# A change to a kernel

A Trainium2 kernel in Tile for eight cores. Each change is traced through the code before it is run; then its result is given, and at the end why.

## The inputs

From the reference program:

~~~python
kernel_name = 'mk_audio_tower_d1_tok_audfeat1024_r4_1b0c00'
~~~

The reference program's inputs, by name, type and shape, before any split over the cores:

~~~text
x: bfloat16 [16, 375, 256]
L0_tok_W: bfloat16 [256, 768]
L0_tok_b: bfloat16 [256]
L0_attn_Wi: bfloat16 [768, 256]
L0_attn_conv_w: bfloat16 [384, 1, 4]
L0_attn_conv_b: bfloat16 [384]
L0_attn_Wg: bfloat16 [768, 384]
L0_attn_bg: bfloat16 [768]
L0_attn_forget_base: bfloat16 [384]
L0_attn_Wo: bfloat16 [256, 384]
L0_ffn_w1: bfloat16 [1024, 256]
L0_ffn_b1: bfloat16 [1024]
L0_ffn_w2: bfloat16 [256, 1024]
L0_ffn_b2: bfloat16 [256]
~~~

## The kernel

This version passes the check below.

~~~python
from concourse import mybir, bass
from concourse.masks import make_identity
from concourse.replica_groups import get_cc_xor_peer_info
A = mybir.ActivationFunctionType
O = mybir.AluOpType
BF = mybir.dt.bfloat16
F = mybir.dt.float32
U16 = mybir.dt.uint16
ET = mybir.EngineType
NT = 369
TP = 123
def input_shard_spec():
    return {"x": (("core_a", "core_b", "hbm"), None, None)}
def kernel(tc, ins, outs):
    nc = tc.nc
    act, dve, pool, pe, sp = nc.scalar, nc.vector, nc.gpsimd, nc.tensor, nc.sync
    x = ins["x"][:, :, :].rearrange("b t f -> (b t) f")
    out_view = outs[0][:, :, :].rearrange("(r b) (j p) f -> b j p r f", r=8, p=TP)
    with (
        tc.tile_pool(name="p", bufs=1) as p,
        tc.tile_pool(name="w", bufs=4) as wk,
        tc.tile_pool(name="ps", bufs=1, space=bass.MemoryType.PSUM) as ps_pool,
        tc.manual_schedule(),
    ):
        warm = p.tile([128, 256], BF, name="warm")
        dve.memset(warm[:], 0.0)
        ident = p.tile([128, 128], BF, name="ident")
        make_identity(nc, ident[:])
        xT = [p.tile([128, 2, 384], BF, name=f"xT{b}") for b in range(2)]
        xoff = [0, 9]
        WT = p.tile([128, 6, 256], BF, name="WT")
        WiT = p.tile([128, 2, 768], BF, name="WiT")
        WgT = p.tile([128, 3, 768], BF, name="WgT")
        WoT = p.tile([128, 3, 256], BF, name="WoT")
        w1T = p.tile([128, 2, 1024], BF, name="w1T")
        w2T = p.tile([128, 8, 256], BF, name="w2T")
        sp.dma_start_transpose(xT[0][:], x[0:384, :])
        sp.dma_start_transpose(WT[:], ins["L0_tok_W"][:, :])
        rows = p.tile([20, 128], BF, name="rows")
        sp.dma_start(out=rows[14:20, :], in_=ins["L0_attn_bg"][:].rearrange("(c p) -> c p", p=128))
        sp.dma_start_transpose(xT[1][:], x[366:750, :])
        sp.dma_start_transpose(WiT[:], ins["L0_attn_Wi"][:, :])
        sp.dma_start_transpose(WgT[:], ins["L0_attn_Wg"][:, :])
        cw = p.tile([128, 3, 4], BF, name="cw")
        act.dma_start(out=cw[:], in_=ins["L0_attn_conv_w"][:, :, :].rearrange("(c p) o k -> p c (o k)", p=128))
        act.dma_start(out=rows[3:6, :], in_=ins["L0_attn_forget_base"][:].rearrange("(c p) -> c p", p=128))
        act.dma_start(out=rows[0:3, :], in_=ins["L0_attn_conv_b"][:].rearrange("(c p) -> c p", p=128))
        act.dma_start(out=rows[6:14, :], in_=ins["L0_ffn_b1"][:].rearrange("(c p) -> c p", p=128))
        tokb = p.tile([128, 256], BF, name="tokb")
        pool.memset(tokb[:], 0.0)
        act.dma_start(out=tokb[0:1], in_=ins["L0_tok_b"][:].unsqueeze(0))
        act.preload_act_table_set("natural_log_exp_and_others")
        bgr = p.tile([128, 768], BF, name="bgr")
        pool.memset(bgr[:], 0.0)
        b2bc = p.tile([128, 256], BF, name="b2bc")
        sp.dma_start(out=bgr[0:1], in_=ins["L0_attn_bg"][:].unsqueeze(0))
        sp.dma_start_transpose(w1T[:], ins["L0_ffn_w1"][:, :])
        sp.dma_start_transpose(w2T[:], ins["L0_ffn_w2"][:, :])
        sp.dma_start_transpose(WoT[:], ins["L0_attn_Wo"][:, :])
        sp.dma_start(out=b2bc[:], in_=ins["L0_ffn_b2"][:].partition_broadcast(128))
        ones = p.tile([128, NT], BF, name="ones")
        dve.memset(ones[:], 1.0)
        mhalf3 = p.tile([128, 3], F, name="mhalf3")
        dve.memset(mhalf3[:], -0.5)
        mhalf = p.tile([128, 1], F, name="mhalf")
        dve.memset(mhalf[:], -0.5)
        c1 = p.tile([128, 1], F, name="c1")
        dve.memset(c1[:], 1.0 + 1e-6)
        one = p.tile([128, 1], F, name="one")
        dve.memset(one[:], 1.0)
        o256 = p.tile([128, 128], BF, name="o256")
        dve.memset(o256[:], 1.0 / 256)
        o1024 = p.tile([128, 128], BF, name="o1024")
        dve.memset(o1024[:], 1.0 / 1024)
        gu = [p.tile([128, 3, 372], BF, name=f"gu{b}") for b in range(2)]
        for b in range(2):
            pool.memset(gu[b][:, :, 0:3], 0.0)
        h1 = [p.tile([TP, 3, 256], BF, name=f"h1_{b}") for b in range(2)]
        h2 = [p.tile([TP, 3, 256], BF, name=f"h2_{b}") for b in range(2)]
        hb = [p.tile([TP, 3, 256], F, name=f"hb_{b}") for b in range(2)]
        mine = [p.tile([TP, 3, 256], BF, name=f"mine_{b}") for b in range(2)]
        every = [[p.tile([TP, 8, 256], BF, name=f"every_{b}{j}") for j in range(3)] for b in range(2)]
        hn1T = [p.tile([128, 2, NT], BF, name=f"hn1T_{b}") for b in range(2)]
        hn2T = [p.tile([128, 2, NT], BF, name=f"hn2T_{b}") for b in range(2)]
        gg = [p.tile([128, 3, NT], BF, name=f"gg_{b}") for b in range(2)]
        uu = [p.tile([128, 3, NT], BF, name=f"uu_{b}") for b in range(2)]
        th = [p.tile([128, 3, NT], F, name=f"th_{b}") for b in range(2)]
        si = [p.tile([128, 3, NT], BF, name=f"si_{b}") for b in range(2)]
        al = [p.tile([128, 3, NT], F, name=f"al_{b}") for b in range(2)]
        a2 = [p.tile([128, 3, NT], F, name=f"a2_{b}") for b in range(2)]
        be = [p.tile([128, 3, NT], BF, name=f"be_{b}") for b in range(2)]
        xt = [p.tile([128, 3, NT], BF, name=f"xt_{b}") for b in range(2)]
        hs = [p.tile([128, 3, NT], BF, name=f"hs_{b}") for b in range(2)]
        y = [p.tile([128, 3, NT], BF, name=f"y_{b}") for b in range(2)]
        g1 = [p.tile([128, 8, NT], BF, name=f"g1_{b}") for b in range(2)]
        w1s = p.tile([128, 2, 1024], BF, name="w1s")
        w1a = p.tile([128, 2, 1024], BF, name="w1a")
        w2s = p.tile([128, 8, 256], BF, name="w2s")
        w2a = p.tile([128, 8, 256], BF, name="w2a")
        al1 = p.tile([128, 2, 512], BF, name="al1")
        al2 = p.tile([128, 256], BF, name="al2")
        cwf = p.tile([128, 3, 4], F, name="cwf")
        diag = p.tile([128, 12, 128], BF, name="diag")
        cols = p.tile([128, 20], F, name="cols")
        convb, fb, b1c = cols[:, 0:3], cols[:, 3:6], cols[:, 6:14]
        bgh = p.tile([128, 6], F, name="bgh")
        nabs = p.tile([128, 3], F, name="nabs")
        sps = p.tile([128, 3], F, name="sps")
        spl = p.tile([128, 3], F, name="spl")
        kk = p.tile([128, 3], F, name="kk")
        psum = ps_pool.tile([128, 8, 512], F, name="psum")
        ring = {"banks": [4, 5, 6, 7], "n": 0}
        def tm():
            bank = ring["banks"][ring["n"] % len(ring["banks"])]
            ring["n"] += 1
            return psum[:, bank]
        def set_ring(*banks):
            ring["banks"], ring["n"] = banks, 0
        class LN:
            mv = None
            def __init__(self, dst, res):
                self.dst = dst
                self.res = res
                self.h = tm()[0:TP, 0:256]
            def copy(self):
                act.copy(out=self.res, in_=self.h)
            def st1(self):
                self.st = wk.tile([TP, 6], F, name="st")
                dve.bn_stats(out=self.st[:], in_=self.h)
            def st2(self):
                if self.mv is None:
                    self.mv = wk.tile([TP, 2], F, name="mv")
                dve.bn_aggr(out=self.mv[:], in_=self.st[:])
            def st3(self):
                self.rs = wk.tile([TP, 1], F, name="rs")
                dve.tensor_scalar(out=self.rs[:], in0=self.mv[:, 1:2], scalar1=1e-5, scalar2=None, op0=O.add)
                pool.tensor_tensor(out=self.rs[:], in0=self.rs[:], in1=mhalf[0:TP], op=O.pow)
            def stats(self):
                self.st1()
                self.st2()
                self.st3()
            def norm(self, src=None):
                self.hn = wk.tile([TP, 256], BF, name="hn")
                dve.tensor_scalar(out=self.hn[:], in0=self.res if src is None else src, scalar1=self.mv[:, 0:1], scalar2=self.rs[:], op0=O.subtract, op1=O.mult)
            def transpose(self):
                self.pt = tm().bitcast(BF)[:, 0:248].rearrange("p (k t) -> p k t", k=2)[:, :, 0:TP]
                for k in range(2):
                    pe.transpose(self.pt[:, k], self.hn[:, 128 * k:128 * (k + 1)], ident[0:TP, 0:TP])
            def evac(self, eng=None):
                if eng is act:
                    act.copy(out=self.dst, in_=self.pt)
                else:
                    dve.tensor_copy(out=self.dst, in_=self.pt)
        def rstd(ts):
            n = len(ts)
            mv, rs = ts[0].mv3, ts[0].rs3
            j = ts[0].j
            dve.tensor_scalar(out=rs[:, j:j + n], in0=mv[:, j:j + n, 1], scalar1=1e-5, scalar2=None, op0=O.add)
            pool.tensor_tensor(out=rs[:, j:j + n], in0=rs[:, j:j + n], in1=mhalf3[0:TP, 0:n], op=O.pow)
        def share(ts):
            mv3 = wk.tile([TP, 3, 2], F, name="mv3")
            rs3 = wk.tile([TP, 3], F, name="rs3")
            for j, t in enumerate(ts):
                t.j, t.mv3, t.rs3 = j, mv3, rs3
                t.mv, t.rs = mv3[:, j], rs3[:, j:j + 1]
        def stats2(ta, tb):
            ta.st1()
            tb.st1()
            ta.st2()
            tb.st2()
            ta.st3()
            tb.st3()
        def tok(b, j):
            t = LN(hn1T[b][:, :, TP * j:TP * (j + 1)], h1[b][:, j])
            for o in range(3):
                for k in range(2):
                    s = xoff[b] + 3 * o + TP * j
                    pe.matmul(t.h, xT[b][:, k, s:s + TP], WT[:, 2 * o + k, :], start=(o == 0 and k == 0), stop=False)
            pe.matmul(t.h, ones[:, 0:TP], tokb[:], start=False, stop=True)
            return t
        def warmup(n, bank=None):
            pw = tm() if bank is None else psum[:, bank]
            for _ in range(n):
                pe.matmul(pw[:, 0:256], warm[:, 0:128], warm[:], start=True, stop=True)
        def fm(bank, *parts):
            for i, mm in enumerate(parts):
                for n, (l, r) in enumerate(mm):
                    pe.matmul(psum[:, bank + i, 0:NT], l, r, start=(n == 0), stop=(n == len(mm) - 1))
            return psum[:, bank:bank + len(parts), 0:NT]
        def mm_wi(b, c):
            return [(WiT[:, k, 128 * c:128 * (c + 1)], hn1T[b][:, k]) for k in range(2)]
        def mm_conv(b, c):
            return [(diag[:, 4 * c + k], gu[b][:, c, k:k + NT]) for k in range(4)]
        def mm_wg(b, c):
            bias = [] if b == 0 else [(bgr[:, 128 * c:128 * (c + 1)], ones[:])]
            return bias + [(WgT[:, k, 128 * c:128 * (c + 1)], uu[b][:, k]) for k in range(3)]
        def uu_evac(b, c, ps):
            dve.tensor_scalar(out=uu[b][:, c], in0=ps, scalar1=convb[:, c:c + 1], scalar2=None, op0=O.add)
        def uu_evac_act(b, c, ps):
            act.activation(out=uu[b][:, c], in_=ps, func=A.Identity, bias=convb[:, c:c + 1])
        def tanh(b, c, ps, bias=None):
            dst = th[b][:, c] if c < 3 else si[b][:, c - 3]
            if bias is None:
                act.activation(out=dst, in_=ps, func=A.Tanh, scale=0.5)
            else:
                act.activation(out=dst, in_=ps, func=A.Tanh, scale=0.5, bias=bias)
        def tanh2(b, c, ps):
            dst = th[b][:, c:c + 2] if c < 3 else si[b][:, c - 3:c - 1]
            act.activation(out=dst, in_=ps, func=A.Tanh, scale=0.5)
        def gated_u1(b):
            dve.tensor_scalar(out=si[b][:], in0=si[b][:], scalar1=1.0, scalar2=None, op0=O.add)
        def gated_u2(b):
            dve.tensor_tensor(out=si[b][:], in0=si[b][:], in1=uu[b][:], op=O.mult)
        def alpha(b, c):
            act.activation(out=al[b][:, c], in_=th[b][:, c], func=A.Exp, scale=kk[:, c:c + 1], bias=kk[:, c:c + 1])
        def alpha2(b, c, eng=pool):
            eng.tensor_tensor(out=a2[b][:, c], in0=al[b][:, c], in1=al[b][:, c], op=O.mult)
        def beta(b, c0, c1_):
            act.activation(out=be[b][:, c0:c1_], in_=a2[b][:, c0:c1_], func=A.Sqrt, scale=-1.0, bias=c1[:])
        def make_xt(b, c0, c1_):
            dve.tensor_tensor(out=xt[b][:, c0:c1_], in0=be[b][:, c0:c1_], in1=si[b][:, c0:c1_], op=O.mult)
        def scan(b, c):
            dve.tensor_tensor_scan(out=hs[b][:, c], data0=al[b][:, c], data1=xt[b][:, c], initial=0.0, op0=O.mult, op1=O.add)
        def gate(b, c, eng=dve):
            eng.tensor_tensor(out=y[b][:, c], in0=gg[b][:, c], in1=hs[b][:, c], op=O.mult)
        def wo(b, j, t=None, cs=range(3)):
            if t is None:
                t = LN(hn2T[b][:, :, TP * j:TP * (j + 1)], h2[b][:, j])
                pe.matmul(t.h, ident[0:TP, 0:TP], h1[b][:, j], start=True, stop=False)
                t.mm = None
            for c in cs:
                t.mm = pe.matmul(t.h, y[b][:, c, TP * j:TP * (j + 1)], WoT[:, c, :], start=False, stop=(c == 2))
            return t
        def ffn1(b, t0_, t1_, cs=range(8), banks=(0, 1, 2, 3)):
            n = t1_ - t0_
            for c in cs:
                ps = psum[:, banks[c % len(banks)], 0:n]
                for k in range(2):
                    pe.matmul(ps, w1s[:, k, 128 * c:128 * (c + 1)], hn2T[b][:, k, t0_:t1_], start=(k == 0), stop=(k == 1))
                act.activation(out=g1[b][:, c, t0_:t1_], in_=ps, func=A.Gelu, bias=b1c[:, c:c + 1])
        def add_b2(b, j):
            pool.tensor_tensor(out=hb[b][:, j], in0=h2[b][:, j], in1=b2bc[0:TP], op=O.add)
        def ffn2(b, j, ps, cs=range(8)):
            ps = ps[0:TP, 0:256]
            for c in cs:
                pe.matmul(ps, g1[b][:, c, TP * j:TP * (j + 1)], w2s[:, c], start=(c == 0), stop=(c == 7))
            if 7 in cs:
                return finish(b, j, ps)
        def ffn2_pair(b, j, bank, cs, end=True):
            for c in cs:
                for i in range(2):
                    pe.matmul(bank[0:TP, 256 * i:256 * i + 256], g1[b][:, c, TP * (j + i):TP * (j + i + 1)], w2s[:, c], start=(c == 0 and i == 0), stop=(c == 7 and i == 1))
            if end and 7 in cs:
                return [finish(b, j + i, bank[0:TP, 256 * i:256 * i + 256]) for i in range(2)]
        def finish(b, j, ps):
            return dve.tensor_tensor(out=mine[b][:, j], in0=ps, in1=hb[b][:, j], op=O.add)
        def sign1(dst, src):
            dve.tensor_scalar(out=dst, in0=src, scalar1=-(2.0 ** -126), scalar2=2.0 ** -126, op0=O.max, op1=O.min)
        def sign2(dst):
            dve.tensor_scalar(out=dst, in0=dst, scalar1=2.0 ** 126, scalar2=None, op0=O.mult)
        def magnitude(dst, src):
            dve.tensor_scalar(out=dst.bitcast(U16), in0=src.bitcast(U16), scalar1=0x7FFF, scalar2=None, op0=O.bitwise_and)
        def scale_w1(k, i):
            pool.tensor_tensor(out=w1s[:, k, 512 * i:512 * (i + 1)], in0=w1s[:, k, 512 * i:512 * (i + 1)], in1=al1[:, i], op=O.mult)
        def scale_w2(q):
            pool.tensor_tensor(out=w2s[:, 2 * q:2 * q + 2], in0=w2s[:, 2 * q:2 * q + 2], in1=al2[:].unsqueeze(1).to_broadcast([128, 2, 256]), op=O.mult)
        warmup(18)
        dve.tensor_copy(out=cwf[:], in_=cw[:])
        for n in range(12):
            dve.tensor_scalar(out=diag[:, n], in0=ident[:], scalar1=cwf[:, n // 4, n % 4:n % 4 + 1], scalar2=None, op0=O.mult)
        t0 = [tok(0, 0)]
        pcol = psum[:, 0].bitcast(BF)[:, 0:20]
        pe.transpose(pcol, rows[:], ident[0:20, 0:20])
        dve.tensor_copy(out=cols[:], in_=pcol)
        dve.scalar_tensor_tensor(out=nabs[:], in0=fb, scalar=-1.0, in1=fb, op0=O.mult, op1=O.min)
        act.activation(out=sps[:], in_=nabs[:], func=A.Exp)
        act.activation(out=spl[:], in_=sps[:], func=A.Ln, bias=one[:])
        t0 += [tok(0, 1), tok(0, 2)]
        t0[0].stats()
        t0[0].copy()
        t0[1].stats()
        t0[1].copy()
        t0[2].st1()
        t0[2].copy()
        act.preload_act_table_set("gelu_and_others")
        t0[0].norm()
        t0[2].st2()
        t0[1].norm()
        t0[2].st3()
        t1 = [tok(1, 0)]
        t0[0].transpose()
        t0[0].evac()
        t1[0].st1()
        t1[0].copy()
        t1.append(tok(1, 1))
        t0[2].norm()
        t0[1].transpose()
        t1[0].st2()
        t0[1].evac()
        t0[2].transpose()
        t1.append(tok(1, 2))
        t0[2].evac()
        t1[1].st1()
        t1[1].copy()
        t1[0].st3()
        t1[1].st2()
        t1[2].st1()
        t1[2].copy()
        t1[1].st3()
        dve.scalar_tensor_tensor(out=kk[:], in0=fb, scalar=0.0, in1=spl[:], op0=O.max, op1=O.add)
        ps_a = fm(0, mm_wi(0, 3), mm_wi(0, 4))
        t1[2].st2()
        dve.tensor_copy(out=gu[0][:, 0, 3:372], in_=ps_a[:, 0])
        act.copy(out=gu[0][:, 1, 3:372], in_=ps_a[:, 1])
        t1[2].st3()
        t1[0].norm()
        t1[1].norm()
        ps_b = fm(2, mm_wi(0, 5), mm_wi(0, 0))
        act.copy(out=gu[0][:, 2, 3:372], in_=ps_b[:, 0])
        act.activation(out=gg[0][:, 0], in_=ps_b[:, 1], func=A.Gelu)
        ps_c = fm(0, mm_wi(0, 1), mm_wi(0, 2))
        act.activation(out=gg[0][:, 1:3], in_=ps_c, func=A.Gelu)
        set_ring(6, 7, 5)
        t1[2].norm()
        dve.tensor_scalar(out=kk[:], in0=kk[:], scalar1=-4.0, scalar2=None, op0=O.mult)
        dve.tensor_scalar(out=bgh[:], in0=cols[:, 14:20], scalar1=0.5, scalar2=None, op0=O.mult)
        for j in range(3):
            t1[j].transpose()
            t1[j].evac()
        ps_a = fm(2, mm_conv(0, 0), mm_conv(0, 1))
        magnitude(w1a[:], w1T[:])
        uu_evac(0, 0, ps_a[:, 0])
        sign1(w1s[:], w1T[:])
        uu_evac_act(0, 1, ps_a[:, 1])
        act.preload_act_table_set("exp_and_others")
        ps_b = fm(4, mm_conv(0, 2))
        uu_evac(0, 2, ps_b[:, 0])
        ps_a = fm(0, mm_wi(1, 3), mm_wi(1, 4))
        ps_b = fm(6, mm_wi(1, 5))
        act.copy(out=gu[1][:, 0, 3:372], in_=ps_a[:, 0])
        dve.tensor_copy(out=gu[1][:, 1, 3:372], in_=ps_a[:, 1])
        dve.tensor_copy(out=gu[1][:, 2, 3:372], in_=ps_b[:, 0])
        pool.tensor_scalar(out=WoT[:], in0=WoT[:], scalar1=0.5, scalar2=None, op0=O.mult)
        ps_a = fm(2, mm_wg(0, 0), mm_wg(0, 1))
        ps_b = fm(5, mm_wg(0, 2))
        ps_c = fm(0, mm_conv(1, 0))
        tanh(0, 0, ps_a[:, 0], bgh[:, 0:1])
        tanh(0, 1, ps_a[:, 1], bgh[:, 1:2])
        alpha(0, 0)
        alpha2(0, 0)
        tanh(0, 2, ps_b[:, 0], bgh[:, 2:3])
        alpha(0, 1)
        alpha2(0, 1)
        alpha(0, 2)
        alpha2(0, 2)
        sign2(w1s[:])
        magnitude(w2a[:], w2T[:])
        def alpha1(i):
            ps = psum[:, (2, 5)[i]]
            for k in range(2):
                pe.matmul(ps, o256[:], w1a[:, k, 512 * i:512 * (i + 1)], start=(k == 0), stop=(k == 1))
            return ps
        def scale_w1s(i, ps):
            dve.tensor_copy(out=al1[:, i], in_=ps)
            scale_w1(0, i)
            scale_w1(1, i)
        uu_evac(1, 0, ps_c[:, 0])
        scale_w1s(0, alpha1(0))
        ps_a = fm(6, mm_wg(0, 3), mm_wg(0, 4))
        tanh(0, 3, ps_a[:, 0], bgh[:, 3:4])
        tanh(0, 4, ps_a[:, 1], bgh[:, 4:5])
        ps_a = fm(4, mm_wg(0, 5))
        tanh(0, 5, ps_a[:, 0], bgh[:, 5:6])
        act.preload_act_table_set("sqrt_and_others")
        beta(0, 0, 1)
        beta(0, 1, 3)
        act.preload_act_table_set("exp_and_others")
        sign1(w2s[:], w2T[:])
        sign2(w2s[:])
        ps_c = fm(1, mm_conv(1, 1))
        gated_u1(0)
        uu_evac(1, 1, ps_c[:, 0])
        ps_c = fm(0, mm_conv(1, 2))
        ps_d = alpha1(1)
        uu_evac(1, 2, ps_c[:, 0])
        gated_u2(0)
        make_xt(0, 0, 1)
        scale_w1s(1, ps_d)
        ps_a = fm(0, mm_wg(1, 0), mm_wg(1, 1))
        ps_b = fm(7, mm_wg(1, 2))
        ps_c = fm(5, mm_wg(1, 3), mm_wg(1, 4))
        ps_d = fm(4, mm_wg(1, 5))
        tanh2(1, 0, ps_a)
        tanh(1, 2, ps_b[:, 0])
        for c in range(3):
            alpha(1, c)
        tanh2(1, 3, ps_c)
        tanh(1, 5, ps_d[:, 0])
        act.preload_act_table_set("sqrt_and_others")
        scan(0, 0)
        make_xt(0, 1, 3)
        gate(0, 0)
        scan(0, 1)
        gate(0, 1)
        scan(0, 2)
        alpha2(1, 0)
        alpha2(1, 1)
        gate(0, 2)
        set_ring(2, 0, 1)
        t0 = [wo(0, j, None, range(2)) for j in range(3)]
        for j in range(3):
            wo(0, j, t0[j], [2])
        wo0_last = t0[2].mm
        pal2 = psum[:, 5]
        for k in range(8):
            pe.matmul(pal2[:, 0:256], o1024[:], w2a[:, k], start=(k == 0), stop=(k == 7))
        warmup(9, 6)
        alpha2(1, 2, dve)
        share(t0)
        t0[0].st1()
        t0[1].st1()
        t0[0].st2()
        t0[1].st2()
        rstd(t0[0:2])
        t0[2].st1()
        dve.tensor_copy(out=al2[:], in_=pal2[:, 0:256])
        t0[2].st2()
        gated_u1(1)
        rstd(t0[2:3])
        for q in range(4):
            scale_w2(q)
        beta(1, 0, 1)
        beta(1, 1, 3)
        act.preload_act_table_set("gelu_and_others")
        set_ring(4, 3, 4)
        t0[0].norm(t0[0].h)
        t0[0].transpose()
        t0[1].norm(t0[1].h)
        t0[0].evac()
        ps_a = fm(7, mm_wi(1, 0))
        act.activation(out=gg[1][:, 0], in_=ps_a[:, 0], func=A.Gelu)
        t0[1].transpose()
        t0[2].norm(t0[2].h)
        t0[1].evac()
        fm(5, mm_wi(1, 1))
        t0[2].transpose()
        t0[2].evac()
        fm(6, mm_wi(1, 2))
        act.activation(out=gg[1][:, 1:3], in_=psum[:, 5:7, 0:NT], func=A.Gelu)
        gated_u2(1)
        make_xt(1, 0, 1)
        scan(1, 0)
        make_xt(1, 1, 3)
        scan(1, 1)
        gate(1, 0)
        scan(1, 2)
        gate(1, 1)
        gate(1, 2)
        with tc.collective(replica_groups=[list(range(8))], shared_outs=[e[:] for ev in every for e in ev], sems=6) as cc:
            tc.add_manual_dep(
                cc.barrier_signals[0], wo0_last.ins.name,
                mybir.DependencyInfo(mybir.DependencyClass.Sync, mybir.DependencyReason.DATA),
                reason="ready once the weights' transposes are done")
            def out0(k):
                ffn2_pair(0, 0, psum[:, 6], [k])
            def out0b(k):
                ffn2(0, 2, psum[:, 5], [k])
            def hidden(b, c, t0_, t1_, bank, col):
                for k in range(2):
                    pe.matmul(psum[:, bank, col:col + t1_ - t0_], w1s[:, k, 128 * c:128 * (c + 1)], hn2T[b][:, k, t0_:t1_], start=(k == 0), stop=(k == 1))
            def gelu(b, c, t0_, t1_, bank):
                act.activation(out=g1[b][:, c, t0_:t1_], in_=psum[:, bank, 0:t1_ - t0_], func=A.Gelu, bias=b1c[:, c:c + 1])
            def hidden0(c):
                bank = (4, 3, 7, 5, 4, 3, 7, 4)[c]
                hidden(0, c, 0, NT, bank, 0)
                gelu(0, c, 0, NT, bank)
            for c in range(2):
                hidden0(c)
            for j in range(3):
                t0[j].copy()
                add_b2(0, j)
            for c in range(2, 5):
                hidden0(c)
            out0(0)
            set_ring(2, 0, 1)
            t1 = [wo(1, j, None, []) for j in range(3)]
            hidden0(5)
            out0(1)
            for j in range(3):
                wo(1, j, t1[j], [0])
            hidden0(6)
            for j in range(3):
                wo(1, j, t1[j], [1, 2])
            share(t1)
            t1[0].st1()
            t1[1].st1()
            t1[0].copy()
            t1[0].st2()
            t1[1].st2()
            rstd(t1[0:2])
            t1[2].st1()
            t1[2].st2()
            rstd(t1[2:3])
            hidden0(7)
            t1[1].copy()
            t1[2].copy()
            out0(2)
            out0b(0)
            out0b(1)
            out0b(2)
            out0(3)
            out0b(3)
            out0(4)
            out0b(4)
            out0(5)
            set_ring(2, 0, 1)
            T2 = 2 * TP
            bank1 = (7, 3, 4, 1, 6, 5, 7, 3)
            t1[0].norm()
            t1[0].transpose()
            out0b(5)
            t1[1].norm()
            t1[0].evac()
            t1[1].transpose()
            out0(6)
            t1[2].norm()
            t1[1].evac()
            for c in range(3):
                hidden(1, c, 0, TP, bank1[c], 0)
            t1[2].transpose()
            t1[2].evac()
            ffn2_pair(0, 0, psum[:, 6], [7], False)
            finish(0, 0, psum[0:TP, 6, 0:256])
            finish(0, 1, psum[0:TP, 6, 256:512])
            for c in range(3):
                hidden(1, c, TP, T2, bank1[c], TP)
                gelu(1, c, 0, T2, bank1[c])
            out0b(6)
            out0b(7)
            for j in range(3):
                add_b2(1, j)
            def hidden1(c):
                hidden(1, c, 0, T2, bank1[c], 0)
                gelu(1, c, 0, T2, bank1[c])
            def hidden2(c):
                bank = (4, 6, 5, 7, 3, 4, 6, 5)[c]
                hidden(1, c, T2, NT, bank, 0)
                gelu(1, c, T2, NT, bank)
            def out1(j, *cs):
                ffn2(1, j, psum[:, (2, 0, 1)[j]], cs)
            hidden1(3)
            for c in range(4, 8):
                hidden1(c)
                out1(0, c - 4)
            hidden2(0)
            out1(0, 4, 5)
            hidden2(1)
            out1(0, 6, 7)
            for c in range(2, 6):
                hidden2(c)
                out1(1, c - 2)
            for c in range(6, 8):
                hidden2(c)
                out1(1, 2 * c - 8, 2 * c - 7)
            out1(2, *range(8))
            pieces = [[(0, 0)], [(0, 1)], [(0, 2)], [(1, 0)], [(1, 1)], [(1, 2)]]
            for arm in tc.SwitchCoreId([ET.Pool, ET.SP], n=512):
                r = arm.logical % 8
                if r == 0:
                    cc.wait_entry_barrier(synchronizes=[every[0][0][:]])
                    n = sum(get_cc_xor_peer_info(arm.logical ^ q, q, node_id_4=arm.node_id_4).peer_dma_mask.bit_count() for q in range(1, 8))
                    for i, piece in enumerate(pieces):
                        for b, j in piece:
                            sp.dma_start(out=out_view[b, j][:, 0:1], in_=mine[b][:, j].unsqueeze(1))
                        cc.wait_inc(cc.sems[i], n * len(piece), acquire=[every[b][j][:] for b, j in piece])
                        for b, j in piece:
                            sp.dma_start(out=out_view[b, j][:, 1:8], in_=every[b][j][:, 1:8])
                else:
                    pi = get_cc_xor_peer_info(arm.logical, r, node_id_4=arm.node_id_4)
                    for i, piece in enumerate(pieces):
                        for b, j in piece:
                            cc.remote_dma(every[b][j][:, r], mine[b][:, j], remote_sem=cc.sems[i], pid=pi.peer_pid, routing_id=pi.peer_routing_id, dma_engine_mask=pi.peer_dma_mask)
~~~

## The check

Each version is built for the chip and then run in the instruction-level simulator with its race detector on. The run must end, and the outputs must be finite and agree with the reference within bounds. A version can fail by a data race, a semaphore race, a deadlock, NaN or inf, wrong values, a read of memory that it has not written, or a refusal by the build. The simulator fills memory that was never written with NaN and refuses most reads of bytes that still belong to an earlier tile. Tile gives a tile its slot at its first write; tiles of one tag take their slots in the order in which the code first writes them, while other ready work may be reordered; a deadlock over slots is found when the kernel is built.

## Change 1, to the kernel above

~~~diff
--- before.py
+++ after.py
@@ -436,17 +436,16 @@
         t0[0].norm(t0[0].h)
         t0[0].transpose()
         t0[1].norm(t0[1].h)
-        t0[0].evac()
+        t0[0].evac(act)
         ps_a = fm(7, mm_wi(1, 0))
+        t0[1].transpose()
+        t0[1].evac(act)
+        t0[2].norm(t0[2].h)
+        fm(5, mm_wi(1, 1))
+        fm(6, mm_wi(1, 2))
+        t0[2].transpose()
+        t0[2].evac(act)
         act.activation(out=gg[1][:, 0], in_=ps_a[:, 0], func=A.Gelu)
-        t0[1].transpose()
-        t0[2].norm(t0[2].h)
-        t0[1].evac()
-        fm(5, mm_wi(1, 1))
-        t0[2].transpose()
-        t0[2].evac()
-        fm(6, mm_wi(1, 2))
-        act.activation(out=gg[1][:, 1:3], in_=psum[:, 5:7, 0:NT], func=A.Gelu)
         gated_u2(1)
         make_xt(1, 0, 1)
         scan(1, 0)
@@ -454,8 +453,6 @@
         scan(1, 1)
         gate(1, 0)
         scan(1, 2)
-        gate(1, 1)
-        gate(1, 2)
         with tc.collective(replica_groups=[list(range(8))], shared_outs=[e[:] for ev in every for e in ev], sems=6) as cc:
             tc.add_manual_dep(
                 cc.barrier_signals[0], wo0_last.ins.name,
@@ -476,6 +473,9 @@
                 gelu(0, c, 0, NT, bank)
             for c in range(2):
                 hidden0(c)
+            act.activation(out=gg[1][:, 1:3], in_=psum[:, 5:7, 0:NT], func=A.Gelu)
+            gate(1, 1)
+            gate(1, 2)
             for j in range(3):
                 t0[j].copy()
                 add_b2(0, j)
@@ -486,9 +486,12 @@
             t1 = [wo(1, j, None, []) for j in range(3)]
             hidden0(5)
             out0(1)
+            hidden0(6)
             for j in range(3):
                 wo(1, j, t1[j], [0])
-            hidden0(6)
+            out0b(0)
+            out0b(1)
+            out0(2)
             for j in range(3):
                 wo(1, j, t1[j], [1, 2])
             share(t1)
@@ -504,21 +507,18 @@
             hidden0(7)
             t1[1].copy()
             t1[2].copy()
-            out0(2)
-            out0b(0)
-            out0b(1)
             out0b(2)
             out0(3)
             out0b(3)
             out0(4)
             out0b(4)
             out0(5)
+            out0b(5)
             set_ring(2, 0, 1)
             T2 = 2 * TP
             bank1 = (7, 3, 4, 1, 6, 5, 7, 3)
             t1[0].norm()
             t1[0].transpose()
-            out0b(5)
             t1[1].norm()
             t1[0].evac()
             t1[1].transpose()
~~~

### Trace

1. Hunks in order.
 - Hunk 1: the three `t0[j].evac` calls move from VectorE to ScalarE (`evac(act)`). `fm(5, ...)` and `fm(6, ...)` now precede `t0[2].transpose()`. The Gelu of bank 7 follows all evacuations. The Gelu of banks 5 and 6 leaves this place.
 - Hunk 2: `gate(1, 1)` and `gate(1, 2)` leave.
 - Hunk 3: that Gelu (writes `gg[1][:, 1:3]`) and the two gates (write `y[1]`) return after `hidden0(0)` and `hidden0(1)`, inside the collective block.
 - Hunk 4: `hidden0(6)` moves ahead of `wo(1, j, t1[j], [0])`; `out0b(0)`, `out0b(1)` (bank 5) and `out0(2)` (bank 6) move up.
 - Hunk 5: their old places go, and `out0b(5)` moves ahead of `t1[0].norm()`.

2. Legality of `act.copy(out=self.dst, in_=self.pt)`. Source is a bf16 view of PSUM, destination bf16 SBUF `hn2T[0]`. The Trainium skill's PSUM page lets ScalarE read any dtype at a multiple of its element size. Partitions 0..127, free shape 2 x 123 on both sides. The active table set is `gelu_and_others`; copy is filler in every set. Legal.

3. Are the ring banks of the transposes safe? `set_ring(4, 3, 4)` gives t0[0] bank 4, t0[1] bank 3, t0[2] bank 4. The third transpose overwrites bank 4 only after `t0[0].evac(act)`, which stands earlier in the code, so Tile has a PE-after-ACT dependency to enforce. t0[0..2].h sit in banks 2, 0, 1 from `set_ring(2, 0, 1)`, untouched.

4. Can anything overwrite banks 5 and 6 between `fm` and the delayed Gelu? Writers in between: `t0[2].transpose()` bank 4; `hidden0(0)` bank 4; `hidden0(1)` bank 3. The tuple is `(4, 3, 7, 5, 4, 3, 7, 4)`, so bank 5 is next written by `hidden0(3)` and bank 6 by `out0(0)`, both after the Gelu in the text. Before `fm(5)`, bank 5 held `pal2`, read by the earlier `al2` copy; bank 6 held `warmup(9, 6)` output that nobody reads. The Gelu sees whole groups.

5. Bank 7: `ps_a = fm(7, mm_wi(1, 0))` is read by `act.activation(out=gg[1][:, 0], ...)` before `hidden0(2)` writes bank 7. `hidden0(0)` writes bank 4 after `t0[2].evac(act)`, `hidden0(1)` bank 3 after `t0[1].evac(act)`. Each reuse follows its reader.

6. Do the gates read data already produced? `gate(1, 0)` reads `gg[1][:, 0]`, written above it. `gate(1, 1)` and `gate(1, 2)` now stand directly after the Gelu that writes `gg[1][:, 1:3]`, and after `scan(1, 1)`, `scan(1, 2)`. Had the gates stayed behind they would have read unwritten bytes, but they moved along. Their readers, `wo(1, j, t1[j], [1, 2])`, come later still.

7. Could the delayed Gelu make a cycle? ACT order: evacuations, Gelu bank 7, gelu(0,0), gelu(0,1), Gelu 5:7, `t0[j].copy()`. PE order: `fm`s, transpose, hidden 0, 1, 2, 3. Each instruction depends only on ones earlier in the text, and engine queues keep the text's order, so no cycle can form. No new collective wait appears; the barrier signal still depends on `wo0_last`.

8. Hunk 4, bank 5: `hidden0(3)` writes it and `gelu(0, 3)` reads it before `out0b(0)` starts with `start=(c == 0)`. Later `hidden0` values use 4, 3, 7, 4, so bank 5's group is undisturbed until `hidden1(5)`, after `out0b(7)` and its `finish`. Inputs: out0b(0) and (1) need `g1[0]` chunks 0 and 1, out0(2) chunk 2; all written by hidden0(0..2).

9. Are all chunks still summed once? out0: 0, 1, 2, 3, 4, 5, 6, then `[7]` by `ffn2_pair`. out0b: 0, 1 early; 2, 3, 4, 5, then 6, 7. Each once, in order, start at 0 and stop at 7. Bank 6's pair shares one `first_mm` at c == 0, i == 0; `wo(1)` groups stay in 2, 0, 1, so no clear hits them.

10. `wo(1)` group: identity start, then [0], then [1, 2]; interleaved matmuls hit banks 7, 5 and 6 only. `t1[0].transpose()` reuses bank 2 after stats and `t1[0].copy()`. `wk` tags: `hn` is first written t0[0], t0[1], t0[2] as before, with 4 slots and earlier tiles already transposed.

11. Weighing: no fault found. The riskiest access is the Gelu of `psum[:, 5:7, 0:NT]` delayed past two hidden chunks; the bank tuple, putting bank 5 at chunk 3, and `out0(0)` placed after it, close that. The forecast is a pass.

Verdict before the run: it passes the check (chance of passing: 94 in 100).

### Result

The version passed the check.

## Why change 1 passed

A near version read memory that it had not written, or went out of bounds:

~~~text
concourse.bass_interp.WorkerFailure: Worker process crashed during simulation: 1 (exit code 1), 2 (exit code 1), 3 (exit code 1), 4 (exit code 1), 5 (exit code 1), 6 (exit code 1), 7 (exit code 1), 8 (exit code 1)
Worker 1 raised RuntimeError: Attempt to read data for sbuf tensor gg_1_181 (id: 49) accessed memory that's uninitialized
(The other workers' errors are in this exception's `raised`, and on stderr.)
~~~

From that version to this one:

~~~diff
--- before.py
+++ after.py
@@ -454,6 +454,4 @@
         gate(1, 0)
         scan(1, 2)
-        gate(1, 1)
-        gate(1, 2)
         with tc.collective(replica_groups=[list(range(8))], shared_outs=[e[:] for ev in every for e in ev], sems=6) as cc:
             tc.add_manual_dep(
@@ -477,4 +475,6 @@
                 hidden0(c)
             act.activation(out=gg[1][:, 1:3], in_=psum[:, 5:7, 0:NT], func=A.Gelu)
+            gate(1, 1)
+            gate(1, 2)
             for j in range(3):
                 t0[j].copy()
~~~

The place most easily broken is `gg[1][:, 1:3]`. The change moves its only writer, `act.activation(out=gg[1][:, 1:3], in_=psum[:, 5:7, 0:NT], func=A.Gelu)`, below `hidden0(0)` and `hidden0(1)`, while `gate(1, c)` reads `gg[b][:, c]` on VectorE. What keeps it right is that `gate(1, 1)` and `gate(1, 2)` now follow that Gelu. `gate(1, 0)` may stay above, because chunk 0 comes from the bank 7 Gelu before it.

The near version left the two gates after `scan(1, 2)`, ahead of the writer. Tile tracks a dependency from the accesses already traced, so a read traced before any write has no producer to wait for. The message names `gg_1_181` as uninitialized. It does not print the instruction; `gate(1, 1)` is likely the first, since it is the earlier of the two misplaced reads. The rule comes from the check and the message: a version can fail by a read of SBUF that was never written, and here the gate's read is refused.

The delayed Gelu's source also holds. Bank 5 is next written by `hidden0(3)` and bank 6 by `out0(0)`, both below it in the code.

The trace in hindsight. The forecast was right. Step 6 decided it: it names the moved gates, their writer above them, and the unwritten read that would follow had they stayed, which is what the near version's run shows. Step 4 closes the other risk, the lifetime of banks 5 and 6; its bank tuple recounts correctly, with bank 5 at chunk 3.

Step 8 recounts correctly: the next writer of bank 5 after the `out0b` group is `hidden1(5)`, which stands after `out0b(7)`. Step 9's chunk sums recount to 0 through 7 once each. Step 10 is false in "interleaved matmuls hit banks 7, 5 and 6 only": `hidden0(5)` also stands between the identity start and `wo(1, j, t1[j], [0])`, and the tuple gives it bank 3. This does no harm, since the `wo(1)` groups sit in banks 2, 0 and 1. The result settles the doubts on the bank reuse and the ScalarE evacuations for the simulator only; a chip was not run.

To carry over. When a change delays the only writer of a tile slice, find every reader of that slice and check that each still stands after the writer in the code; then check that the delayed writer's PSUM source banks are not rewritten in between.
